# Two-layer transformer: decay attention, ternary feed-forward, rotary softmax attention, integer-weight feed-forward

A Trainium2 kernel in Tile, and a series of changes to it. Each change is traced through the code, then its result is given.

The kernel runs 4096 tokens through two layers and passes data between phases in DRAM tiles such as `x1`, `s0`, `s1` and `xnT_d`. Layer 1's attention walks 32 units (batch, group of four heads, half of the queries) in steps of a software pipeline: `top` finds each query's maximum score, `turn_max` lays the negated maxima along the free dimension, and `LAG` steps behind `expo` forms the exponentials, which `weigh` applies to the values one step later. Between them, generator chains from `heads_in` and `wo_out` project the next heads and the outputs, eight advances to a chain, four on each step, through the one-slot PSUM tag `acc1`. Tile orders every access behind the accesses it depends on and gives each tag its slots. `manual_schedule` keeps the tensor engine in the order of the code, and `keep_in_program_order` does so for single instructions on other engines.

## The inputs

The reference program's inputs, by name, type and shape:

~~~text
L0_attn_x: float32 [4, 1024, 512]
L0_attn_Wqkv: float32 [512, 1536]
L0_attn_bqkv: float32 [1536]
L0_attn_Wout: float32 [512, 512]
L0_attn_bout: float32 [512]
L0_attn_slopes: float32 [16]
L0_ffn_w_fc: float32 [2048, 512]
L0_ffn_w_proj: float32 [512, 2048]
L1_attn_wq: float32 [512, 512]
L1_attn_wk: float32 [512, 512]
L1_attn_wv: float32 [512, 512]
L1_attn_wo: float32 [512, 512]
L1_ffn_wq_gate: int32 [1408, 512]
L1_ffn_s_gate: float32 [1408]
L1_ffn_wq_up: int32 [1408, 512]
L1_ffn_s_up: float32 [1408]
L1_ffn_wq_down: int32 [512, 1408]
L1_ffn_s_down: float32 [512]
~~~

## The kernel

This version passes the check below. Parts that the changes do not touch are left out, as marked.

~~~python
import math
from collections import deque
from contextlib import ExitStack
import numpy as np
import concourse.bass as bass
import concourse.tile as tile
from concourse import mybir
from concourse.masks import make_identity
from concourse._compat import with_exitstack
F32 = mybir.dt.float32
F32R = mybir.dt.float32r
I32 = mybir.dt.int32
AF = mybir.ActivationFunctionType
ALU = mybir.AluOpType
AX = mybir.AxisListType
P = 128
B, N, D = 4, 1024, 512
NT = B * N
H, HD = 16, 32
KD = D // P
NTILE = NT // P
BLK = 512
TPB = BLK // P
NBLK = NT // BLK
# ... lines 25 to 27 left out
QEPS = 1e-6
@with_exitstack
def kernel_body(ctx, tc, ins, out):
    nc = tc.nc
    PSUM = bass.MemoryType.PSUM
    const = ctx.enter_context(tc.tile_pool(name="const", bufs=1))
    dram = ctx.enter_context(tc.tile_pool(name="dram", bufs=1, space=bass.MemoryType.DRAM))
# ... lines 35 to 37 left out
    def big(name):
        return psum.tile([P, 2, 512], F32, tag="big", name=name)
    def acc(name):
        return psum.tile([P, 512], F32, tag="acc", name=name)
    def tr(name):
        return psum.tile([P, 4, P], F32, tag="tr", name=name)
    x1 = dram.tile([NT, D], F32, tag="x1", name="x1")
    x1_t = x1.rearrange("(t p) d -> t p d", p=P)
    s0 = dram.tile([NT, D], F32, tag="s0", name="s0")
    s0_t = s0.rearrange("(t p) d -> t p d", p=P)
    ident = const.tile([P, P], F32, tag="ident", name="ident")
    make_identity(nc, ident)
    ones = const.tile([P, P], F32, tag="ones", name="ones")
    nc.vector.memset(ones, 1.0)
    eps5 = const.tile([P, 1], F32, tag="eps5", name="eps5")
    nc.vector.memset(eps5, 1e-5)
    eps6 = const.tile([P, 1], F32, tag="eps6", name="eps6")
    nc.vector.memset(eps6, 1e-6)
    onesr = const.tile([P, P], F32R, tag="onesr", name="onesr")
    nc.vector.tensor_copy(onesr, ones)
    xpool = ctx.enter_context(tc.tile_pool(name="xn", bufs=2, reuse_waits="tile"))
    def xpair(name):
        return [xpool.tile([P, KD, BLK], F32, tag=f"xp{n}", name=f"{name}_{n}") for n in range(2)]
    es1 = ExitStack()
    w0 = es1.enter_context(tc.tile_pool(name="w0", bufs=1, reuse_waits="tile"))
    shared = ("wk", "wq", "wv", "wo")
    def shared_tile(tag, name):
        return w0.tile([P, KD, D], F32, tag=tag, name=name)
    layer0 = ctx.enter_context(ExitStack())
    st0 = [const.tile([P, TPB, 4], F32, tag=f"st0_{i}", name=f"st0_{i}") for i in range(NBLK)]
    st1 = const.tile([P, NTILE, 2], F32, tag="st1", name="st1")
    shift = const.tile([P, NTILE], F32, tag="shift", name="shift")
    one_i = const.tile([P, TPB], I32, tag="one_i", name="one_i")
    nc.vector.memset(one_i, 1)
    xnT_d = [dram.tile([KD, P, N], F32, tag=f"xnT{b}", name=f"xnT_d{b}") for b in range(B)]
    xp0_d = [
        [dram.tile([KD, P, BLK], F32, tag=f"xp0_{i}_{m}", name=f"xp0_d{i}_{m}") for m in range(2)]
        for i in range(NBLK)
    ]
    more_d = dram.tile([NBLK, BLK], F32, tag="more", name="more_d")
    def moments(pool, src, dst, name, pinned=False):
        n = src.shape[1] // 512
        bs = pool.tile([P, n, 6], F32, tag=f"bs{n}", name=f"bs_{name}")
        for c in range(n):
            seen = nc.vector.bn_stats(bs[:, c, :], src[:, c * 512 : (c + 1) * 512])
            if pinned:
                tc.keep_in_program_order(seen)
        nc.vector.bn_aggr(dst, bs.rearrange("p c s -> p (c s)"))
    def inv_std(v, eps):
        nc.scalar.activation(v, v, AF.Sqrt, bias=eps)
        nc.vector.reciprocal(v, v)
    def root(v, eps, pool, name, pinned=False):
        n = v.shape[1]
        w = pool.tile([P, 3, n], F32, tag="rw", name=f"rw_{name}")
        bits = pool.tile([P, n], I32, tag="rb", name=f"rb_{name}")
# ... lines 93 to 105 left out
    def norm1(blk, pool):
        ts = slice(blk * TPB, (blk + 1) * TPB)
        root(st1[:, ts, 1], 1e-5, pool, f"n{blk}", True)
        nc.vector.scalar_tensor_tensor(
            shift[:, ts], st1[:, ts, 0], -1.0, st1[:, ts, 1], ALU.mult, ALU.mult
        )
    def transpose_to(dst, src, name, on_scalar):
        t = tr(f"tr_{name}")
        for k in range(4):
            nc.tensor.transpose(t[:, k, :], src[:, k * P : (k + 1) * P], ident)
        if on_scalar:
            nc.scalar.copy(dst, t)
        else:
            nc.vector.tensor_copy(dst, t)
    NH0 = FF0 // P
    f0w = layer0.enter_context(tc.tile_pool(name="f0w", bufs=1, reuse_waits="tile"))
    f0s = layer0.enter_context(tc.tile_pool(name="f0s", bufs=2, reuse_waits="tile"))
# ... lines 123 to 127 left out
    wpj = [f0w.tile([P, D], F32R, tag=f"wpj{c}", name=f"wpj{c}") for c in range(wpj0)]
# ... lines 129 to 135 left out
    gam = {n: f0w.tile([P, 4], F32, tag=f"gam_{n}", name=f"gam_{n}") for n in chunks}
    part0 = {n: f0w.tile([P, NH0], F32, tag=f"part_{n}", name=f"part_{n}") for n in chunks}
    def raw0(n, c, use):
        w = f0s.tile([P, D], F32, tag="raw", name=f"raw_{n}{c}_{use}")
        tc.keep_in_program_order(nc.sync.dma_start(out=w, in_=chunks[n][c]))
        return w
    def magnitude(n, c, w):
        tc.keep_in_program_order(
            nc.vector.tensor_reduce(
                part0[n][:, c : c + 1], w, AX.X, ALU.add, apply_absolute_value=True
            )
        )
    def thresholds(n):
        tot = tr(f"tot_{n}")[:, 0, :]
        nc.tensor.matmul(tot[:, :NH0], lhsT=ones, rhs=part0[n], start=True, stop=True)
        g = gam[n]
        nc.vector.tensor_reduce(g[:, 0:1], tot[:, :NH0], AX.X, ALU.add)
        nc.vector.tensor_scalar(g[:, 0:1], g[:, 0:1], 1.0 / (FF0 * D), None, ALU.mult)
        nc.vector.tensor_scalar(g[:, 1:2], g[:, 0:1], QEPS, 0.5, ALU.add, ALU.mult)
        nc.vector.tensor_scalar(g[:, 2:3], g[:, 1:2], -1.0, None, ALU.mult)
        nc.vector.tensor_scalar(g[:, 3:4], g[:, 0:1], 0.5, None, ALU.mult)
    def ternary(n, c, w):
# ... lines 158 to 162 left out
        neg = f0s.tile([P, D], F32, tag="neg", name=f"neg_{n}{c}", bufs=1)
# ... lines 164 to 180 left out
    def ffn_in(blk):
        xparts[blk] = xpair(f"xp_{blk}")
        for m in range(2):
            tc.keep_in_program_order(
                nc.sync.dma_start(out=xparts[blk][m], in_=xp0_d[blk][m].rearrange("k p n -> p k n"))
            )
    with ExitStack() as es:
        psum = es.enter_context(
            tc.tile_pool(name="psum0", bufs=2, space=PSUM, reuse_waits="tile")
        )
        wp = es.enter_context(tc.tile_pool(name="a0w", bufs=1, reuse_waits="tile"))
        p2 = es.enter_context(tc.tile_pool(name="a0", bufs=2, reuse_waits="tile"))
        xt = {}
        def load_x(blk):
            for i in range(TPB):
                t = blk * TPB + i
                xt[t] = p2.tile([P, D], F32, tag="x", name=f"x0_{t}", bufs=4)
                nc.sync.dma_start(out=xt[t], in_=x_t[t])
# ... lines 199 to 204 left out
        bqk = wp.tile([P, 8], F32, tag="bqk", name="bqk")
# ... lines 206 to 213 left out
        slb = wp.tile([P, H], F32, tag="slb", name="slb")
        nc.sync.dma_start(out=slb, in_=ins["slopes"].partition_broadcast(P))
        slp = wp.tile([P, 4], F32, tag="slp", name="slp")
        nc.sync.dma_start(out=slp, in_=ins["slopes_p"])
        bdmask = wp.tile([P, P], F32, tag="bdmask", name="bdmask")
        nc.sync.dma_start(out=bdmask, in_=ins["c_bdmask"])
        kj = wp.tile([P, 1], F32, tag="kj", name="kj")
# ... lines 221 to 223 left out
        wout = wp.tile([P, KD, D], F32, tag="wout", name="wout")
        nc.sync.dma_start(out=wout, in_=ins["Wout"].rearrange("(k p) n -> p k n", p=P))
        dec = wp.tile([P, H, P], F32, tag="dec", name="dec")
        qdec = held[0][:, 3 * D :].rearrange("p (g i) -> p g i", i=P)
        kdec = wp.tile([P, H], F32, tag="kdec", name="kdec")
        blkdec = wp.tile([P, 4], F32, tag="blkdec", name="blkdec")
        state = [wp.tile([P, TPB + 1, P], F32, tag=f"st{g}", name=f"state{g}") for g in range(4)]
        xnTs, vs, oTs = {}, {}, {}
        mores = {}
        def moments0(blk):
            st = st0[blk]
            for i in range(TPB):
                t = blk * TPB + i
                moments(p2, xt[t], st[:, i, 0:2], f"a{t}", True)
            nc.vector.tensor_copy(st[:, :, 2], st[:, :, 1])
            inv_std(st[:, :, 1], eps5)
            xnTs[blk] = p2.tile([P, KD, BLK], F32, tag="xnT", name=f"xnT0_{blk}")
            norms0(blk)
        def norms0(blk):
            st = st0[blk]
            nc.vector.tensor_tensor(st[:, :, 3], st[:, :, 1], st[:, :, 1], ALU.mult)
            nc.vector.tensor_tensor(st[:, :, 3], st[:, :, 3], st[:, :, 2], ALU.mult)
            inv_std(st[:, :, 3], eps6)
            nc.gpsimd.dma_start(out=more_d[blk].rearrange("(i p) -> p i", p=P), in_=st[:, :, 3])
        def scale(blk):
            more = mores[blk] = p2.tile([P, BLK], F32, tag="s", name=f"more_{blk}")
            tc.keep_in_program_order(
                nc.sync.dma_start(out=more, in_=more_d[blk].partition_broadcast(P))
            )
            for k in range(KD):
                x = xnTs[blk][:, k, :]
                tc.keep_in_program_order(nc.gpsimd.tensor_tensor(x, x, more, ALU.mult))
        def split(blk, k):
            x = xnTs[blk][:, k, :]
            hi = p2.tile([P, BLK], F32, tag="xn", name=f"hi_{blk}_{k}")
            tc.keep_in_program_order(nc.scalar.copy(hi.bitcast(F32R), x))
            tc.keep_in_program_order(
                nc.vector.tensor_tensor(x.bitcast(F32R), x, hi, ALU.subtract)
            )
            for m, part in enumerate((hi, x)):
                tc.keep_in_program_order(nc.gpsimd.dma_start(out=xp0_d[blk][m][k], in_=part))
        def turn0(blk, i):
            st = st0[blk]
            t = blk * TPB + i
            xn = p2.tile([P, D], F32, tag="xn", name=f"xn0_{t}")
            nc.vector.tensor_scalar(
                xn, xt.pop(t), st[:, i, 0:1], st[:, i, 1:2], ALU.subtract, ALU.mult
            )
            transpose_to(xnTs[blk][:, :, i * P : (i + 1) * P], xn, f"x0_{t}", True)
        def values(blk, i):
            if i == 0:
                vs[blk] = p2.tile([P, TPB, D], F32, tag="v", name=f"v0_{blk}")
            a = acc(f"v0ps_{blk}_{i}")
            for k in range(KD):
                nc.tensor.matmul(
                    a, lhsT=xnTs[blk][:, k, i * P : (i + 1) * P], rhs=wqkv[k][:, 2 * D : 3 * D],
                    start=(k == 0), stop=(k == KD - 1),
                )
            nc.vector.tensor_tensor(vs[blk][:, i, :], a, vb, ALU.add)
        def output(blk, i):
# ... lines 284 to 289 left out
            s = p2.tile([P, D], F32, tag="s", name=f"s0_{blk}_{i}")
            nc.vector.tensor_tensor(s, a, boutb, ALU.add)
            nc.sync.dma_start(out=s0_t[blk * TPB + i], in_=s)
        def project(blk, g):
            nm = f"{blk}_{g}"
            qT = p2.tile([P, BLK], F32, tag="qT", name=f"qT0_{nm}")
            kT = p2.tile([P, BLK], F32, tag="kT", name=f"kT0_{nm}")
# ... lines 297 to 306 left out
            qd = p2.tile([P, TPB, P], F32, tag="qd", name=f"qd0_{nm}")
# ... lines 308 to 312 left out
        def used(blk):
            return TPB if blk % 2 == 0 else TPB - 1
        def turn_k(blk, g, kT):
# ... lines 316 to 320 left out
            kd = p2.tile([P, TPB, P], F32, tag="kd", name=f"kd0_{nm}", bufs=1)
# ... lines 322 to 351 left out
        def scores(blk, g, qT, kT):
# ... lines 353 to 363 left out
            for pair in range(2):
                pt = p2.tile([P, 2, TPB, P], F32, tag="pt", name=f"pt0_{nm}_{pair}", bufs=3)
# ... lines 366 to 373 left out
        def outs(blk, g, qd, pts):
# ... lines 375 to 392 left out
            oTs[blk, g] = p2.tile([P, BLK], F32, tag="oT", name=f"oT0_{nm}", bufs=6)
# ... lines 394 to 396 left out
        xnTs[0] = p2.tile([P, KD, BLK], F32, tag="xnT", name="xnT0_0")
        for i in range(TPB + 1):
            if i < TPB:
                bs = p2.tile([P, 1, 6], F32, tag="bs1", name=f"bs_a{i}")
# ... lines 401 to 412 left out
        with tc.tile_pool(name="decw", bufs=1) as dp:
            cst = dp.tile([P, 3, P], F32, tag="cst", name="cst")
# ... lines 415 to 470 left out
    with ExitStack() as es:
        pp = es.enter_context(
            tc.tile_pool(name="psumf0", bufs=1, space=PSUM, reuse_waits="tile")
        )
        p2 = es.enter_context(tc.tile_pool(name="f0", bufs=2, reuse_waits="tile"))
        def tr0(name):
            return pp.tile([P, KD, P], F32, tag="tr", name=name)
        hparts, sums, mvs, x1s, xnTp = {}, {}, {}, {}, {}
        for c in range(wpj0, NH0):
            wpj.append(p2.tile([P, D], F32R, tag=f"wpj{c}", name=f"wpj{c}", bufs=1))
        rows = p2.tile([P, D], F32, tag="rows", name="rows", bufs=1)
        before = None
        def hidden(blk, c):
            nonlocal before
            xp = xparts[blk]
            a = pp.tile([P, BLK], F32, tag="fc", name=f"fc_{blk}_{c}", bufs=2)
# ... lines 487 to 492 left out
            h = p2.tile([P, BLK], F32, tag="h", name=f"h_{blk}_{c}", bufs=3)
            nc.scalar.activation(h, a, AF.Gelu, scale=gam["fc"][:, 0:1])
            hp = [
                p2.tile([P, BLK], F32R, tag=f"hp{n}", name=f"hp{n}_{blk}_{c}", bufs=10)
# ... lines 497 to 499 left out
            sq = p2.tile([P, BLK], F32, tag="sq", name=f"sq_{blk}_{c}")
            nc.scalar.activation(sq, h, AF.Square)
            nc.vector.tensor_tensor(hp[1], h, hp[0].bitcast(F32), ALU.subtract)
            if c == 0:
                sums[blk] = p2.tile([P, 2, BLK], F32, tag="sums", name=f"sums_{blk}")
# ... lines 505 to 513 left out
        def stats(blk):
# ... lines 515 to 522 left out
            mv = mvs[blk] = p2.tile([P, 4, TPB], F32, tag="mv", name=f"mv_{blk}")
# ... lines 524 to 532 left out
        def proj(blk, i, c):
            t = blk * TPB + i
            if c == 0:
                ds[i] = pp.tile([P, D], F32, tag="pj", name=f"pj_{t}", bufs=5)
            for n in range(2):
                nc.tensor.matmul(
                    ds[i], lhsT=hparts[blk, c][n][:, i * P : (i + 1) * P], rhs=wpj[c],
                    start=(c == 0 and n == 0), stop=(c == NH0 - 1 and n == 1),
                )
        def gate(blk, i):
            t = blk * TPB + i
            mv = mvs[blk]
            last = blk == NBLK - 1 and i >= 2
            x = p2.tile([P, D], F32, tag="xl" if last else "xr", name=f"x0r_{t}")
            nc.sync.dma_start(out=x, in_=x_t[t])
            s = p2.tile([P, D], F32, tag="sl" if last else "s", name=f"s0_{t}")
            nc.sync.dma_start(out=s, in_=s0_t[t])
            sc = mv[:, 3, i : i + 1]
            y = p2.tile([P, D], F32, tag="y", name=f"y0_{t}")
            nc.vector.scalar_tensor_tensor(y, rows, mv[:, 0, i : i + 1], ds.pop(i), ALU.mult, ALU.add)
            th = x1s[t] = p2.tile([P, D], F32, tag="th", name=f"th0_{t}", bufs=5)
            nc.scalar.activation(th, y, AF.Tanh, scale=sc)
            nc.vector.scalar_tensor_tensor(th, th, 1.0, y, ALU.add, ALU.mult)
            nc.vector.scalar_tensor_tensor(th, th, sc, s, ALU.mult, ALU.mult)
            add, queue = (nc.vector, nc.gpsimd) if blk == NBLK - 1 else (nc.gpsimd, nc.sync)
            add.tensor_tensor(th, th, x, ALU.add)
            queue.dma_start(out=x1_t[t], in_=th)
            moments(p2, th, st1[:, t, :], f"c{t}")
        def turn_out(blk, i):
            t = blk * TPB + i
            if i == 0:
                xnTp[blk] = p2.tile([P, KD, BLK], F32, tag="xnTp", name=f"xnTp_{blk}", bufs=1)
            xn = p2.tile([P, D], F32, tag="xn", name=f"xn1_{t}")
            nc.scalar.activation(
                xn, x1s.pop(t), AF.Identity, bias=shift[:, t : t + 1], scale=st1[:, t, 1:2]
            )
            tp = tr0(f"tr_x1_{t}")
            for k in range(KD):
                nc.tensor.transpose(tp[:, k, :], xn[:, k * P : (k + 1) * P], ident)
            nc.scalar.copy(xnTp[blk][:, :, i * P : (i + 1) * P], tp)
            if i == TPB - 1:
                b, h = divmod(blk, 2)
                nc.sync.dma_start(
                    out=xnT_d[b].rearrange("k p n -> p k n")[:, :, h * BLK : (h + 1) * BLK],
                    in_=xnTp.pop(blk),
                )
        es.enter_context(tc.manual_schedule(engines={mybir.EngineType.PE}))
        W = {}
# ... lines 581 to 618 left out
    s1 = dram.tile([NT, D], F32, tag="s1", name="s1")
    s1_t = s1.rearrange("(t p) d -> t p d", p=P)
    sg, su, sg2, sgu = [
        const.tile([P, NH1], F32, tag=n, name=n) for n in ("sg", "su", "sg2", "sgu")
# ... lines 623 to 627 left out
    w1 = es1.enter_context(tc.tile_pool(name="a1w", bufs=1, reuse_waits="tile"))
# ... lines 629 to 635 left out
    def weight(stage, pool, pinned=False):
# ... lines 637 to 639 left out
        if n == "down":
            src = ins["wq_downT"][c * P : (c + 1) * P, :].rearrange("p (k n) -> p k n", n=P)
        else:
            src = ins[f"wq_{n}T"][:, c * P : (c + 1) * P].rearrange("(k p) n -> p k n", p=P)
        load = nc.sync.dma_start(out=q, in_=src)
        j = m // 4
        if j not in fours:
            tag = quads[j] if j < len(quads) else f"wf{j}"
            fours[j] = pool.tile([P, KD, D], F32, tag=tag, name=f"wf{j}")
        w = ws[n, c] = fours[j][:, m % 4, :].bitcast(F32R).rearrange("p (k n) -> p k n", n=P)
        if pinned:
            tc.keep_in_program_order(load)
        def less():
            op = nc.vector.tensor_scalar(w, q, -128.0, None, ALU.add)
            if pinned:
                tc.keep_in_program_order(op)
        return less
    def parts1(blk, stage, pinned=False):
        b, h = divmod(blk, 2)
        xp = [a.bitcast(F32R) for a in xpair(f"xp1_{blk}")]
        for k in range(KD):
            xs = stage(f"xs_{blk}_{k}")
            each = [
                nc.sync.dma_start(out=xs, in_=xnT_d[b][k, :, h * BLK : (h + 1) * BLK]),
                nc.scalar.copy(xp[0][:, k, :], xs),
                nc.vector.tensor_tensor(
                    xp[1][:, k, :], xs, xp[0][:, k, :].bitcast(F32), ALU.subtract
                ),
            ]
            if pinned:
                for op in each:
                    tc.keep_in_program_order(op)
        return xp
    with ExitStack() as es:
        wp = es.enter_context(tc.tile_pool(name="a1c", bufs=1, reuse_waits="tile"))
        p2 = es.enter_context(tc.tile_pool(name="a1", bufs=2, reuse_waits="tile"))
        def ring(name):
            return pp.tile([P, 2, 512], F32, tag="ring", name=name, bufs=3)
        def acc1(name):
            return pp.tile([P, 512], F32, tag="acc1", name=name)
        TB = N // P
        QKS = 1.0 / math.sqrt(HD)
        xnTs, heads = {}, {}
        def load1(b):
            xnTs[b] = xpair(f"xnT1_{b}")
            for h in range(2):
                load = nc.sync.dma_start(
                    out=xnTs[b][h],
                    in_=xnT_d[b].rearrange("k p n -> p k n")[:, :, h * BLK : (h + 1) * BLK],
                )
                if b:
                    tc.keep_in_program_order(load)
        load1(0)
        cs = w1.tile([P, 2, N], F32, tag="cs", name="cs")
        nc.sync.dma_start(out=cs, in_=ins["c_rope"])
        twice = []
        second = wp.tile([P, 1], F32, tag="second", name="second")
        nc.sync.dma_start(out=second, in_=ins["c_second"])
        partner = []
        for i in range(2):
            m2 = wp.tile([P, TPB, P], F32, tag=f"m2_{i}", name=f"m2_{i}")
            nc.gpsimd.memset(m2, 0.0)
            twice.append(m2)
            rr = wp.tile([P, 512], F32, tag=f"rr_{i}", name=f"rr_{i}")
            nc.gpsimd.memset(rr, 0.0)
            partner.append(rr)
        def cols4(out, lhsT, rhs, start, stop):
            for r0 in range(0, P, HD):
                nc.tensor.matmul(
                    out[r0 : r0 + HD, :], lhsT=lhsT[:, r0 : r0 + HD], rhs=rhs,
                    start=start, stop=stop,
                )
        def late(i):
            t = NTILE - TPB + i
            x = p2.tile([P, D], F32, tag="x", name=f"x1_{t}", bufs=1)
            tc.keep_in_program_order(nc.sync.dma_start(out=x, in_=x1_t[t]))
            xn = p2.tile([P, D], F32, tag="xn", name=f"xn1_{t}", bufs=1)
            tc.keep_in_program_order(
                nc.scalar.activation(
                    xn, x, AF.Identity, bias=shift[:, t : t + 1], scale=st1[:, t, 1:2]
                )
            )
            return xn
        def late_turn(i, xn):
            cols = slice((TB - TPB + i) * P, (TB - TPB + i + 1) * P)
            tp = acc1(f"tr_x1_l{i}").rearrange("p (k c) -> p k c", c=P)
            for k in range(KD):
                nc.tensor.transpose(tp[:, k, :], xn[:, k * P : (k + 1) * P], ident)
            xt = p2.tile([P, KD, P], F32, tag="xt", name=f"xt_l{i}", bufs=1)
            nc.scalar.copy(xt, tp)
            nc.sync.dma_start(out=xnT_d[B - 1].rearrange("k p n -> p k n")[:, :, cols], in_=xt)
        def heads_in(b, g, bank):
            nm = f"{b}_{g}"
            v = p2.tile([P, TB, P], F32, tag="v", name=f"v1_{nm}", bufs=3)
            kT = p2.tile([P, N], F32, tag="wkT", name=f"wkT1_{nm}", bufs=3)
            qT = p2.tile([P, N], F32, tag="wqT", name=f"wqT1_{nm}", bufs=3)
            heads[b, g] = v, kT, qT
            def turned(n, dst, half):
                xnT = xnTs[b][half]
                a = bank(f"{n}1_{nm}_{half}")
                for k in range(KD):
                    for j in range(2):
                        part = slice(j * 256, (j + 1) * 256)
                        cols4(
                            a[:, part], W[n][:, k, g * P : (g + 1) * P], xnT[:, k, part], k == 0 and j == 0, k == KD - 1 and j == 1,
                        )
                        if k < KD - 1 or j == 0:
                            yield
                cols = slice(half * 512, (half + 1) * 512)
                raw = p2.tile([P, 512], F32, tag="raw", name=f"raw_{n}_{nm}_{half}")
                nc.scalar.copy(raw, a)
                rr = partner[half]
                for r0 in range(0, P, HD):
                    for d0, s0 in ((r0, r0 + HD // 4), (r0 + HD // 4, r0)):
                        nc.sync.dma_start(
                            out=rr[d0 : d0 + HD // 4, :], in_=raw[s0 : s0 + HD // 4, :]
                        )
                nc.vector.tensor_tensor(dst[:, cols], a, cs[:, 0, cols], ALU.mult)
                nc.gpsimd.tensor_tensor(rr, rr, cs[:, 1, cols], ALU.mult)
                nc.gpsimd.tensor_tensor(dst[:, cols], dst[:, cols], rr, ALU.add)
                yield
            def straight(half):
                xnT = xnTs[b][half]
                a = bank(f"v1ps_{nm}_{half}")
                for i in range(TPB):
                    for k in range(KD):
                        cols4(
                            a[:, i * P : (i + 1) * P], xnT[:, k, i * P : (i + 1) * P],
                            W["wv"][:, k, g * P : (g + 1) * P], k == 0, k == KD - 1,
                        )
                        if k % 2 and (k < KD - 1 or i < TPB - 1):
                            yield
                nc.scalar.copy(
                    v[:, half * TPB : (half + 1) * TPB, :], a.rearrange("p (c e) -> p c e", e=P)
                )
                yield
            return [turned(n, dst, half) for n, dst in (("wk", kT), ("wq", qT)) for half in range(2)] + [
                straight(half) for half in range(2)
            ]
        def total(z, part, kb, n):
            for h in range(4):
                nc.tensor.matmul(
                    z[h * HD : (h + 1) * HD, :], lhsT=ones[:, :HD], rhs=part[:, h, :],
                    start=(kb == 0), stop=(kb == n - 1),
                )
        def divide(u, yr, z):
            b, g, qh = u
            zs = p2.tile([P, 512], F32, tag="zs", name=f"zs_{b}_{g}_{qh}", bufs=1)
            nc.scalar.copy(zs, z)
            yT = p2.tile([P, 512], F32, tag=f"yT{qh}", name=f"yT_{b}_{g}_{qh}", bufs=5 + qh)
            for c in range(TPB):
                cols = slice(c * P, (c + 1) * P)
                nc.vector.reciprocal(zs[:, cols], zs[:, cols])
            nc.gpsimd.tensor_tensor(yT, yr, zs, ALU.mult)
            yTs[b][g, qh] = yT
        def wo_out(b, qh, yT, bank):
            def chain(i):
# ... lines 797 to 807 left out
                so = p2.tile([P, D], F32, tag="so", name=f"so_{b}_{i}")
# ... lines 809 to 813 left out
        def spread(name):
            nonlocal spots
            spots += 1
            return ring(name)[:, 0, :] if spots % 2 else acc1(name)
        def advance(parts):
            nonlocal chain
            for _ in range(parts):
                if chain is not None:
                    next(chain)
        def top(u, j, pair, mx):
            b, g, qh = units[u]
            _, kT, qT = heads[b, g]
            qt, n = j // 2, j % 2
            sq = ring(f"sq_{u}_{j}_{pair}")
            q0 = qh * 512 + qt * P
            for hh in range(2):
                r = slice((2 * pair + hh) * HD, (2 * pair + hh + 1) * HD)
                nc.tensor.matmul(
                    sq[:, hh, :], lhsT=qT[r, q0 : q0 + P],
                    rhs=kT[r, n * 512 : (n + 1) * 512], start=True, stop=True,
                )
            nc.vector.tensor_reduce(mx[:, qt, 2 * pair : 2 * pair + 2, n], sq, AX.X, ALU.max)
        def turn_max(u):
            tp = ring(f"tr_m_{u}")[:, 0, :] if u == nu - 1 else acc1(f"tr_m_{u}")
            for i in range(TPB):
                nc.tensor.transpose(tp[:, i * P : (i + 1) * P], twice[u % 2][:, i, :], ident)
            mf = p2.tile([P, 512], F32, tag="mf", name=f"mf_{u}", bufs=1)
            nc.scalar.copy(mf, tp)
            mh = p2.tile([P, 512], F32R, tag="mh", name=f"mh_{u}", bufs=1)
            nc.scalar.copy(mh, mf)
            mTs[u] = p2.tile([P, 512], F32R, tag="mT", name=f"mT_{u}")
            nc.vector.scalar_tensor_tensor(
                mTs[u], mh.bitcast(F32), second, mf, ALU.mult, ALU.add
            )
        def expo(u, kb, pT):
            b, g, qh = units[u]
            _, kT, qT = heads[b, g]
            sks = [ring(f"sk_{u}_{kb}_{pair}") for pair in range(2)]
            for h in range(4):
                r = slice(h * HD, (h + 1) * HD)
                nc.tensor.matmul(
                    sks[h // 2][:, h % 2, :], lhsT=kT[r, kb * P : (kb + 1) * P],
                    rhs=qT[r, qh * 512 : (qh + 1) * 512], start=True, stop=False,
                )
            for h in range(4):
                r = slice(h * HD, h * HD + 2)
                nc.tensor.matmul(
                    sks[h // 2][:, h % 2, :], lhsT=onesr[r, :], rhs=mTs[u][r, :],
                    start=False, stop=True,
                )
            for pair in range(2):
                nc.scalar.activation(
                    pT[:, 2 * pair : 2 * pair + 2, :], sks[pair], AF.Exp, scale=QKS
                )
        def weigh(u, kb, pT, y):
            v = heads[units[u][0], units[u][1]][0]
            for h in range(4):
                r = slice(h * HD, (h + 1) * HD)
                nc.tensor.matmul(
                    y[r, :], lhsT=v[:, kb, r], rhs=pT[:, h, :],
                    start=(kb == 0), stop=(kb == TB - 1),
                )
        loaded = None
        def exps(e):
            if not 0 <= e < TB * nu:
                return
            u, kb = divmod(e, TB)
            pT = pTs[e] = p2.tile([P, 4, 512], F32, tag="pT", name=f"pT_{e}", bufs=3)
            expo(u, kb, pT)
            if u == nu - 2:
                return
            k0 = TB // 2 if u == nu - 1 else 0
            add = nc.vector if e + LAG >= TB * nu else nc.gpsimd
            if kb == k0 + 1:
                parts[u] = p2.tile([P, 4, 512], F32, tag="part", name=f"part_{u}")
                add.tensor_tensor(parts[u], pTs[e - 1], pT, ALU.add)
            elif kb > k0:
                add.tensor_tensor(parts[u], parts[u], pT, ALU.add)
        def raw1(name):
            return p2.tile([P, 512], F32, tag="raw", name=name)
        es.enter_context(tc.manual_schedule(engines={mybir.EngineType.PE}))
        units = [(b, g, qh) for b in range(B) for g in range(4) for qh in range(2)]
        nu, LAG = len(units), TB + 2
        yTs = {b: {} for b in range(B)}
        chain = None
        with tc.tile_pool(name="psumst", bufs=1, space=PSUM, reuse_waits="tile") as ps:
            banks = [ps.tile([P, 512], F32, tag=f"b{i}", name=f"first_{i}") for i in range(8)]
            firsts = [banks[i] for i in (0, 1, 5, 7, 4, 3)]
            for m, c in enumerate(heads_in(0, 0, lambda name: firsts.pop(0))):
                chain = c
                advance(8)
                if m == 3:
                    norm1(NBLK - 1, p2)
        pp = es.enter_context(
            tc.tile_pool(name="psuma", bufs=1, space=PSUM, reuse_waits="tile")
        )
        must, spare = deque(), deque()
        mx, mTs, pTs, ys, parts, lates, soon = {}, {}, {}, {}, {}, {}, {}
        for s in range(TB * nu + LAG + 1):
            e = s - LAG
            if s % (2 * TB) == 0 and s < TB * nu:
                assert not must
                n = s // (2 * TB) + 1
                if n < 4 * B:
                    b, g = divmod(n, 4)
                    must.extend(heads_in(b, g, acc1))
                    if g == 3 and b + 1 < B:
                        load1(b + 1)
                left = 2
            if s in soon and s < TB * nu:
                spare.extend(wo_out(*soon.pop(s), acc1))
            if s % 2 == 0:
                chain = None
                if spare and left and s < TB * nu:
                    chain = spare.popleft()
                    left -= 1
                elif must:
                    chain = must.popleft()
            if s == 2 * TB:
                W["wo"] = shared_tile("wo", "wo")
                tc.keep_in_program_order(
                    nc.sync.dma_start(
                        out=W["wo"], in_=ins["woT"].rearrange("(k p) n -> p k n", p=P)
                    )
                )
            if s % 4 == 0 and s // 4 < TPB:
                lates[s + 2] = s // 4, late(s // 4)
            if s < TB * nu:
                u, j = divmod(s, TB)
                if j == 0:
                    mx[u] = p2.tile([P, TPB, 4, 2], F32, tag="mx", name=f"mx_{u}")
                for pair in range(2):
                    top(u, j, pair, mx[u])
                if j == TB - 1:
                    m2 = twice[u % 2].rearrange("p q (h c) -> p q h c", c=HD)
                    for c in range(2):
                        nc.vector.tensor_reduce(m2[:, :, :, c], mx[u], AX.X, ALU.max, negate=True)
                    del mx[u]
            late_exp = s >= TB * nu
            if late_exp:
                exps(e)
            if 1 <= e <= TB * nu:
                u, kb = divmod(e - 1, TB)
                if kb == 0:
                    ys[u] = pp.tile([P, 512], F32, tag="y", name=f"y_{u}")
                weigh(u, kb, pTs[e - 1], ys[u])
                if u >= nu - 2:
                    if kb == 0:
                        z_last = acc1(f"z_{u}")
                    if u < nu - 1 or kb < TB // 2:
                        total(z_last, pTs[e - 1], kb, TB)
                pTs.pop(e - 2, None)
                if kb == TB - 1:
                    yr = p2.tile([P, 512], F32, tag="yr", name=f"yr_{u}", bufs=1)
                    nc.scalar.copy(yr, ys[u])
                    ys[u] = yr
                    if u == nu - 2:
                        divide(units[u], ys.pop(u), z_last)
                        soon[s] = units[u][0], units[u][2], yTs[B - 1]
            held = 0
            zu = (s - 4) // TB - 2
            if s % TB == 0 and 0 < s <= TB * nu:
                turn_max(s // TB - 1)
            elif s % TB == 4 and 0 <= zu < nu - 2:
                z = ring(f"z_{zu}")[:, 0, :] if zu == nu - 3 else acc1(f"z_{zu}")
                total(z, parts.pop(zu), 0, 1)
                divide(units[zu], ys.pop(zu), z)
                b, g, qh = units[zu]
                if g == 3:
                    soon[s + 4] = b, qh, yTs[b]
            elif s in lates:
                late_turn(*lates.pop(s))
            else:
                held = 1
                advance(1)
            if not late_exp:
                exps(e)
            advance(4 - held)
            if TB * nu - 12 <= s < TB * nu:
                nxt = weight(raw1, w0, True)
                if loaded:
# ... lines 995 to 1009 left out
    def ffn1_slots():
        pp = es1.enter_context(
            tc.tile_pool(name="psumf1", bufs=1, space=PSUM, reuse_waits="tile")
        )
        wp = es1.enter_context(tc.tile_pool(name="f1w", bufs=1, reuse_waits="tile"))
        p2 = es1.enter_context(tc.tile_pool(name="f1", bufs=2, reuse_waits="tile"))
        es1.enter_context(tc.manual_schedule(engines={mybir.EngineType.PE}))
        def stage(name):
            return p2.tile([P, 512], F32, tag="stage", name=name, bufs=6)
# ... lines 1019 to 1021 left out
        sdb = wp.tile([P, D], F32, tag="sdb", name="sdb")
        nc.sync.dma_start(out=sdb, in_=ins["s_down"].partition_broadcast(P))
        hparts, ds = {}, {}
        def gated(blk, c, xp):
            gu = []
            for n in ("gate", "up"):
                a = pp.tile([P, BLK], F32, tag="gu", name=f"{n}_{blk}_{c}", bufs=3)
# ... lines 1029 to 1035 left out
            h = p2.tile([P, BLK], F32, tag="h", name=f"h1_{blk}_{c}", bufs=3)
# ... lines 1037 to 1039 left out
            hp = [
                p2.tile([P, BLK], F32R, tag=f"hp{n}", name=f"hp1{n}_{blk}_{c}", bufs=10)
# ... lines 1042 to 1046 left out
        def down(blk, i, c):
            if c == 0:
                ds[i] = pp.tile([P, D], F32, tag="dn", name=f"dn_{blk}_{i}", bufs=5)
            w = ws["down", c].rearrange("p k n -> p (k n)")
            for n in range(2):
                nc.tensor.matmul(
                    ds[i], lhsT=hparts[blk, c][n][:, i * P : (i + 1) * P], rhs=w,
                    start=(c == 0 and n == 0), stop=(c == NH1 - 1 and n == 1),
                )
        def gate(blk, i):
            t = blk * TPB + i
            s = p2.tile([P, D], F32, tag="s", name=f"s1_{t}", bufs=4)
            nc.sync.dma_start(out=s, in_=s1_t[t])
            x = p2.tile([P, D], F32, tag="x", name=f"x2_{t}", bufs=4)
            nc.sync.dma_start(out=x, in_=x1_t[t])
            z = p2.tile([P, D], F32, tag="z", name=f"z1_{t}", bufs=4)
            th = p2.tile([P, D], F32, tag="th", name=f"th1_{t}", bufs=4)
# ... lines 1064 to 1074 left out
        most = const.tile([P, len(order)], F32, tag="most", name="most")
        for g in range(NH1 * NBLK + 2 + 2 * TPB):
# ... lines 1077 to 1097 left out
            if m == len(order):
                over = const.tile([P, 1], F32, tag="over", name="over")
                nc.vector.tensor_reduce(over, most, AX.X, ALU.max)
            if m == len(order) + 2:
                tot = pp.tile([P, BLK], F32, tag="gu", name="tr_over", bufs=3)[0:1, :P]
                nc.tensor.transpose(tot, over, ident)
                top = const.tile([1, 1], F32, tag="top", name="top")
                nc.vector.tensor_reduce(top, tot, AX.X, ALU.max)
                nc.vector.tensor_scalar(top, top, 4095.5, None, ALU.is_gt)
                again = const.tile([1, 1], I32, tag="again", name="again")
                nc.vector.tensor_copy(again, top)
        return again
    def ffn1_whole():
        nonlocal psum
        psum = es1.enter_context(
            tc.tile_pool(name="psum1w", bufs=2, space=PSUM, reuse_waits="tile")
        )
        wp = es1.enter_context(tc.tile_pool(name="f1ww", bufs=1, reuse_waits="tile"))
        p2 = es1.enter_context(tc.tile_pool(name="f1wp", bufs=2, reuse_waits="tile"))
        sg = wp.tile([P, NH1], F32, tag="sg", name="sgw")
        nc.sync.dma_start(out=sg, in_=ins["s_gate"])
        su = wp.tile([P, NH1], F32, tag="su", name="suw")
        nc.sync.dma_start(out=su, in_=ins["s_up"])
        sdb = wp.tile([P, D], F32, tag="sdb", name="sdbw")
        nc.sync.dma_start(out=sdb, in_=ins["s_down"].partition_broadcast(P))
        sg2 = wp.tile([P, NH1], F32, tag="sg2", name="sg2w")
        nc.vector.tensor_scalar(sg2, sg, 0.5, None, ALU.mult)
        sgu = wp.tile([P, NH1], F32, tag="sgu", name="sguw")
        nc.vector.tensor_tensor(sgu, sg2, su, ALU.mult)
        wg, wu, wd = [], [], []
        def weight(n, c, src, lst):
            q = p2.tile([P, KD, P], I32, tag="wint", name=f"{n}_int{c}w", bufs=4)
            nc.sync.dma_start(out=q, in_=src)
            w = wp.tile([P, KD, P], F32, tag=f"w{n}{c}", name=f"w{n}{c}w")
            nc.vector.tensor_scalar(w, q, -128.0, None, ALU.add)
            lst.append(w)
# ... lines 1134 to 1142 left out
        def prep2(blk):
            for i in range(TPB):
                t = blk * TPB + i
                x2[t] = p2.tile([P, D], F32, tag="x", name=f"x2_{t}w", bufs=8)
                nc.sync.dma_start(out=x2[t], in_=x1_t[t])
            xnT = p2.tile([P, KD, BLK], F32, tag="xnT", name=f"xnT2_{blk}w")
            for i in range(TPB):
                t = blk * TPB + i
                xn = p2.tile([P, D], F32, tag="xn", name=f"xn2_{t}w")
# ... lines 1152 to 1159 left out
        def gated(blk, xnT):
            hs = []
            for c in range(NH1):
# ... lines 1163 to 1169 left out
                h = p2.tile([P, BLK], F32, tag="h", name=f"h1_{blk}_{c}w", bufs=13)
# ... lines 1171 to 1177 left out
        def down(blk, hs):
            for i in range(TPB):
                t = blk * TPB + i
                s = p2.tile([P, D], F32, tag="s", name=f"s1_{t}w")
# ... lines 1182 to 1188 left out
                z = p2.tile([P, D], F32, tag="z", name=f"z1_{t}w")
                nc.vector.tensor_tensor(z, d, sdb, ALU.mult)
                th = p2.tile([P, D], F32, tag="th", name=f"th1_{t}w")
# ... lines 1192 to 1208 left out
def _constants():
# ... lines 1210 to 1212 left out
    decay = np.stack([np.maximum(diff, 0), diff >= 0, np.broadcast_to(j, (P, P))], 1).astype(f32)
    bdmask = (j[:, None] // HD == j[None, :] // HD).astype(f32)
    kj = (P - j).astype(f32)[:, None]
    half, quarter = HD // 2, HD // 4
    inv = (f32(1.0) / f32(10000.0) ** (np.arange(0, HD, 2, dtype=f32) / f32(HD))).astype(f32)
    ang = np.arange(N, dtype=f32)[:, None] * inv[None, :]
    rope = np.zeros((P, 2, N), f32)
    for f in range(P):
        i = f % HD
        if i >= half:
            rope[f, 0] = 1.0
            continue
        low = i < quarter
        rope[f, 0] = np.cos(ang[:, i])
        rope[f, 1] = -np.sin(ang[:, i]) if low else np.sin(ang[:, i])
    second = -(j % HD == 1).astype(f32)[:, None]
    return {"c_decay": decay, "c_bdmask": bdmask, "c_kj": kj, "c_second": second, "c_rope": rope}
def kernel(
    L0_attn_x, L0_attn_Wqkv, L0_attn_bqkv, L0_attn_Wout, L0_attn_bout, L0_attn_slopes,
    L0_ffn_w_fc, L0_ffn_w_proj, L1_attn_wq, L1_attn_wk, L1_attn_wv, L1_attn_wo,
    L1_ffn_wq_gate, L1_ffn_s_gate, L1_ffn_wq_up, L1_ffn_s_up, L1_ffn_wq_down, L1_ffn_s_down,
):
    import concourse.bacc as bacc
    from concourse.bass_utils import run_bass_kernel_spmd
    a = np.asarray
    bqkv = a(L0_attn_bqkv)
    given = {
        "x": a(L0_attn_x).reshape(NT, D),
        "Wqkv": a(L0_attn_Wqkv),
        "bqk": bqkv[: 2 * D].reshape(8, P).T,
        "bv": bqkv[2 * D :],
        "Wout": a(L0_attn_Wout),
        "bout": a(L0_attn_bout),
        "slopes": a(L0_attn_slopes),
        "slopes_p": np.repeat(a(L0_attn_slopes), HD).reshape(4, P).T,
        "w_fcT": a(L0_ffn_w_fc).T,
        "w_projT": a(L0_ffn_w_proj).T,
        "wqT": a(L1_attn_wq).T,
        "wkT": a(L1_attn_wk).T,
        "wvT": a(L1_attn_wv).T,
        "woT": a(L1_attn_wo).T,
        "wq_gateT": a(L1_ffn_wq_gate).T,
        "wq_upT": a(L1_ffn_wq_up).T,
        "wq_downT": a(L1_ffn_wq_down).T,
        "s_gate": a(L1_ffn_s_gate).reshape(NH1, P).T,
        "s_up": a(L1_ffn_s_up).reshape(NH1, P).T,
        "s_down": a(L1_ffn_s_down),
        **_constants(),
    }
    nc = bacc.Bacc("TRN2", target_bir_lowering=False, num_devices=1)
    arrays, ins = {}, {}
    for name, v in given.items():
        v = np.ascontiguousarray(v)
        arrays[f"in_{name}"] = v
        ins[name] = nc.dram_tensor(
            f"in_{name}", v.shape, mybir.dt.from_np(v.dtype), kind="ExternalInput"
        ).ap()
    out = nc.dram_tensor("out", (NT, D), F32, kind="ExternalOutput").ap()
    with tile.TileContext(nc) as tc:
        kernel_body(tc, ins, out)
    r = run_bass_kernel_spmd(nc, [arrays], core_ids=[0])
    return r.results[0]["out"].reshape(B, N, D)
~~~

## The check

Each version is built for the chip and then run in the instruction-level simulator with its race detector on. The run must end, and the outputs must be finite and agree with the reference within bounds. A version can fail by a data race (a PSUM bank conflict among them), a semaphore race, a deadlock, NaN or inf, wrong values, a read of memory that it has not written, or a refusal by the build. The simulator fills memory that was never written with NaN and refuses most reads of bytes that still belong to an earlier tile. Tile gives a tile its slot at its first write; tiles of one tag take their slots in the order in which the code first writes them, while other ready work may be reordered; a deadlock over slots is found when the kernel is built.

## Change 1, to the kernel above

This one passes the check and is taken as given; some later changes start from it.

~~~diff
--- before.py
+++ after.py
@@ -53,6 +53,8 @@
     nc.vector.memset(eps5, 1e-5)
     eps6 = const.tile([P, 1], F32, tag="eps6", name="eps6")
     nc.vector.memset(eps6, 1e-6)
+    less128 = const.tile([P, 1], F32, tag="less128", name="less128")
+    nc.vector.memset(less128, -128.0)
     onesr = const.tile([P, P], F32R, tag="onesr", name="onesr")
     nc.vector.tensor_copy(onesr, ones)
     xpool = ctx.enter_context(tc.tile_pool(name="xn", bufs=2, reuse_waits="tile"))
@@ -693,8 +695,6 @@
         cs = w1.tile([P, 2, N], F32, tag="cs", name="cs")
         nc.sync.dma_start(out=cs, in_=ins["c_rope"])
         twice = []
-        second = wp.tile([P, 1], F32, tag="second", name="second")
-        nc.sync.dma_start(out=second, in_=ins["c_second"])
         partner = []
         for i in range(2):
             m2 = wp.tile([P, TPB, P], F32, tag=f"m2_{i}", name=f"m2_{i}")
@@ -837,14 +837,8 @@
             tp = ring(f"tr_m_{u}")[:, 0, :] if u == nu - 1 else acc1(f"tr_m_{u}")
             for i in range(TPB):
                 nc.tensor.transpose(tp[:, i * P : (i + 1) * P], twice[u % 2][:, i, :], ident)
-            mf = p2.tile([P, 512], F32, tag="mf", name=f"mf_{u}", bufs=1)
-            nc.scalar.copy(mf, tp)
-            mh = p2.tile([P, 512], F32R, tag="mh", name=f"mh_{u}", bufs=1)
-            nc.scalar.copy(mh, mf)
             mTs[u] = p2.tile([P, 512], F32R, tag="mT", name=f"mT_{u}")
-            nc.vector.scalar_tensor_tensor(
-                mTs[u], mh.bitcast(F32), second, mf, ALU.mult, ALU.add
-            )
+            nc.scalar.copy(mTs[u], tp)
         def expo(u, kb, pT):
             b, g, qh = units[u]
             _, kT, qT = heads[b, g]
@@ -946,9 +940,15 @@
                     top(u, j, pair, mx[u])
                 if j == TB - 1:
                     m2 = twice[u % 2].rearrange("p q (h c) -> p q h c", c=HD)
-                    for c in range(2):
-                        nc.vector.tensor_reduce(m2[:, :, :, c], mx[u], AX.X, ALU.max, negate=True)
-                    del mx[u]
+                    w = p2.tile([P, TPB, 4, 2], F32, tag="m1", name=f"m1_{u}")
+                    nc.vector.tensor_reduce(
+                        w[:, :, :, 0], mx.pop(u), AX.X, ALU.max, negate=True
+                    )
+                    for out, sign in ((w[:, :, :, 1], -1.0), (m2[:, :, :, 0], 1.0)):
+                        nc.scalar.activation(
+                            out.bitcast(F32R), w[:, :, :, 0], AF.Copy, scale=sign
+                        )
+                    nc.vector.tensor_reduce(m2[:, :, :, 1], w, AX.X, ALU.add)
             late_exp = s >= TB * nu
             if late_exp:
                 exps(e)
@@ -1225,8 +1225,7 @@
         low = i < quarter
         rope[f, 0] = np.cos(ang[:, i])
         rope[f, 1] = -np.sin(ang[:, i]) if low else np.sin(ang[:, i])
-    second = -(j % HD == 1).astype(f32)[:, None]
-    return {"c_decay": decay, "c_bdmask": bdmask, "c_kj": kj, "c_second": second, "c_rope": rope}
+    return {"c_decay": decay, "c_bdmask": bdmask, "c_kj": kj, "c_rope": rope}
 def kernel(
     L0_attn_x, L0_attn_Wqkv, L0_attn_bqkv, L0_attn_Wout, L0_attn_bout, L0_attn_slopes,
     L0_ffn_w_fc, L0_ffn_w_proj, L1_attn_wq, L1_attn_wk, L1_attn_wv, L1_attn_wo,
~~~

## Change 2, on top of change 1

~~~diff
--- before.py
+++ after.py
@@ -695,9 +695,12 @@
         cs = w1.tile([P, 2, N], F32, tag="cs", name="cs")
         nc.sync.dma_start(out=cs, in_=ins["c_rope"])
         twice = []
+        turned_d = [
+            dram.tile([8, 512], F32, tag=f"turned{i}", name=f"turned_d{i}") for i in range(2)
+        ]
         partner = []
         for i in range(2):
-            m2 = wp.tile([P, TPB, P], F32, tag=f"m2_{i}", name=f"m2_{i}")
+            m2 = wp.tile([P, TPB, HD], F32, tag=f"m2_{i}", name=f"m2_{i}")
             nc.gpsimd.memset(m2, 0.0)
             twice.append(m2)
             rr = wp.tile([P, 512], F32, tag=f"rr_{i}", name=f"rr_{i}")
@@ -728,7 +731,7 @@
             xt = p2.tile([P, KD, P], F32, tag="xt", name=f"xt_l{i}", bufs=1)
             nc.scalar.copy(xt, tp)
             nc.sync.dma_start(out=xnT_d[B - 1].rearrange("k p n -> p k n")[:, :, cols], in_=xt)
-        def heads_in(b, g, bank):
+        def heads_in(b, g, bank, queues={}):
             nm = f"{b}_{g}"
             v = p2.tile([P, TB, P], F32, tag="v", name=f"v1_{nm}", bufs=3)
             kT = p2.tile([P, N], F32, tag="wkT", name=f"wkT1_{nm}", bufs=3)
@@ -746,12 +749,13 @@
                         if k < KD - 1 or j == 0:
                             yield
                 cols = slice(half * 512, (half + 1) * 512)
-                raw = p2.tile([P, 512], F32, tag="raw", name=f"raw_{n}_{nm}_{half}")
+                raw = p2.tile([P, 512], F32, tag="raw", name=f"raw_{n}_{nm}_{half}", bufs=3)
                 nc.scalar.copy(raw, a)
                 rr = partner[half]
                 for r0 in range(0, P, HD):
-                    for d0, s0 in ((r0, r0 + HD // 4), (r0 + HD // 4, r0)):
-                        nc.sync.dma_start(
+                    swaps = (r0, r0 + HD // 4), (r0 + HD // 4, r0)
+                    for queue, (d0, s0) in zip(queues.get((n, half), (nc.sync, nc.sync)), swaps):
+                        queue.dma_start(
                             out=rr[d0 : d0 + HD // 4, :], in_=raw[s0 : s0 + HD // 4, :]
                         )
                 nc.vector.tensor_tensor(dst[:, cols], a, cs[:, 0, cols], ALU.mult)
@@ -834,11 +838,19 @@
                 )
             nc.vector.tensor_reduce(mx[:, qt, 2 * pair : 2 * pair + 2, n], sq, AX.X, ALU.max)
         def turn_max(u):
-            tp = ring(f"tr_m_{u}")[:, 0, :] if u == nu - 1 else acc1(f"tr_m_{u}")
-            for i in range(TPB):
-                nc.tensor.transpose(tp[:, i * P : (i + 1) * P], twice[u % 2][:, i, :], ident)
-            mTs[u] = p2.tile([P, 512], F32R, tag="mT", name=f"mT_{u}")
-            nc.scalar.copy(mTs[u], tp)
+            mt = p2.tile([P, TPB, HD], F32, tag="mt", name=f"mt_{u}")
+            nc.vector.transpose(
+                mt.rearrange("p q c -> p (q c)"), twice[u % 2].rearrange("p q c -> p (q c)")
+            )
+            at = turned_d[u % 2]
+            to = at.rearrange("c (q i b) -> i c q b", q=TPB, i=4)
+            for i in range(4):
+                nc.sync.dma_start(out=to[i], in_=mt[i * HD : i * HD + 8])
+            mTs[u] = p2.tile([P, 512], F32, tag="mT", name=f"mT_{u}")
+            for h in range(4):
+                nc.sync.dma_start(
+                    out=mTs[u][h * HD : h * HD + 2, :], in_=at[2 * h : 2 * h + 2, :]
+                )
         def expo(u, kb, pT):
             b, g, qh = units[u]
             _, kT, qT = heads[b, g]
@@ -852,7 +864,7 @@
             for h in range(4):
                 r = slice(h * HD, h * HD + 2)
                 nc.tensor.matmul(
-                    sks[h // 2][:, h % 2, :], lhsT=onesr[r, :], rhs=mTs[u][r, :],
+                    sks[h // 2][:, h % 2, :], lhsT=onesr[r, :], rhs=mTs[u][r, :].bitcast(F32R),
                     start=False, stop=True,
                 )
             for pair in range(2):
@@ -884,16 +896,22 @@
             elif kb > k0:
                 add.tensor_tensor(parts[u], parts[u], pT, ALU.add)
         def raw1(name):
-            return p2.tile([P, 512], F32, tag="raw", name=name)
+            return p2.tile([P, 512], F32, tag="raw", name=name, bufs=3)
         es.enter_context(tc.manual_schedule(engines={mybir.EngineType.PE}))
         units = [(b, g, qh) for b in range(B) for g in range(4) for qh in range(2)]
-        nu, LAG = len(units), TB + 2
+        nu, LAG = len(units), TB + 4
         yTs = {b: {} for b in range(B)}
         chain = None
         with tc.tile_pool(name="psumst", bufs=1, space=PSUM, reuse_waits="tile") as ps:
             banks = [ps.tile([P, 512], F32, tag=f"b{i}", name=f"first_{i}") for i in range(8)]
             firsts = [banks[i] for i in (0, 1, 5, 7, 4, 3)]
-            for m, c in enumerate(heads_in(0, 0, lambda name: firsts.pop(0))):
+            queues = {
+                ("wk", 0): (nc.sync, nc.scalar),
+                ("wk", 1): (nc.sync, nc.gpsimd),
+                ("wq", 0): (nc.sync, nc.scalar),
+                ("wq", 1): (nc.sync, nc.gpsimd),
+            }
+            for m, c in enumerate(heads_in(0, 0, lambda name: firsts.pop(0), queues)):
                 chain = c
                 advance(8)
                 if m == 3:
@@ -910,7 +928,12 @@
                 n = s // (2 * TB) + 1
                 if n < 4 * B:
                     b, g = divmod(n, 4)
-                    must.extend(heads_in(b, g, acc1))
+                    two = (nc.sync, nc.gpsimd) if s == 0 else (nc.sync, nc.sync)
+                    must.extend(
+                        heads_in(
+                            b, g, acc1, {(w, h): two for w in ("wk", "wq") for h in range(2)}
+                        )
+                    )
                     if g == 3 and b + 1 < B:
                         load1(b + 1)
                 left = 2
@@ -939,7 +962,7 @@
                 for pair in range(2):
                     top(u, j, pair, mx[u])
                 if j == TB - 1:
-                    m2 = twice[u % 2].rearrange("p q (h c) -> p q h c", c=HD)
+                    m2 = twice[u % 2][:, :, :8].rearrange("p q (h c) -> p q h c", c=2)
                     w = p2.tile([P, TPB, 4, 2], F32, tag="m1", name=f"m1_{u}")
                     nc.vector.tensor_reduce(
                         w[:, :, :, 0], mx.pop(u), AX.X, ALU.max, negate=True
@@ -971,10 +994,10 @@
                         divide(units[u], ys.pop(u), z_last)
                         soon[s] = units[u][0], units[u][2], yTs[B - 1]
             held = 0
-            zu = (s - 4) // TB - 2
+            zu = (s - 6) // TB - 2
             if s % TB == 0 and 0 < s <= TB * nu:
                 turn_max(s // TB - 1)
-            elif s % TB == 4 and 0 <= zu < nu - 2:
+            if s % TB == 6 and 0 <= zu < nu - 2:
                 z = ring(f"z_{zu}")[:, 0, :] if zu == nu - 3 else acc1(f"z_{zu}")
                 total(z, parts.pop(zu), 0, 1)
                 divide(units[zu], ys.pop(zu), z)
~~~

The change turns the maxima with a vector-engine transpose and a DRAM round trip through `turned_d`, raises `LAG` by two, and spreads the swap DMAs over several queues. Two things are to be checked: whether the block transpose and both DMA sets put each query's pair in its `mTs[u]` rows before `expo` reads them, and whether each `acc1`, `parts` and `heads` tile is free when the shifted steps need it.

`nc.vector.transpose` turns each 32 by 32 block on its own, as the Trainium skill's VectorE page states. `m2` is zeroed whole and filled in columns 0 to 7, so `mt[i*32 + c, q, b]` is `m2[i*32 + b, q, c]`. The store through `to[i]` puts it at `at[c, q*128 + i*32 + b]`, the query's own column. The loads of `at[2 * h : 2 * h + 2, :]` then fill rows `h*32` and `h*32 + 1`, which `expo` reads. Tile orders each hop by its accesses. `turn_max(u)` stands at step 8u+8, the first `expo` at 8u+12.

Every chain of the step loop makes four advances on an even step and four on the next, so no chain holds `acc1` when an even step begins. The `total` at `s % TB == 6` precedes `advance(4 - held)`; unit 29's takes `ring`, because `z_last` holds `acc1` from step 253. `turn_max` takes no bank.

For unit u the step of that `total` is 8u+22. `parts[u]` is last added to at 8u+19 and `yr` copied at 8u+20. `parts[u+2]` begins at 8u+29, so two slots serve. Head group n is last read at 16n+28, and group n+3, which takes its slots, starts at 16n+32.

Verdict: it passes the check.

Result: the version passed the check.

## Change 3, on top of change 1

~~~diff
--- before.py
+++ after.py
@@ -652,9 +652,12 @@
         if pinned:
             tc.keep_in_program_order(load)
         def less():
-            op = nc.vector.tensor_scalar(w, q, -128.0, None, ALU.add)
             if pinned:
-                tc.keep_in_program_order(op)
+                tc.keep_in_program_order(
+                    nc.scalar.activation(w, q, AF.Identity, bias=less128)
+                )
+            else:
+                nc.vector.tensor_scalar(w, q, -128.0, None, ALU.add)
         return less
     def parts1(blk, stage, pinned=False):
         b, h = divmod(blk, 2)
@@ -940,15 +943,12 @@
                     top(u, j, pair, mx[u])
                 if j == TB - 1:
                     m2 = twice[u % 2].rearrange("p q (h c) -> p q h c", c=HD)
-                    w = p2.tile([P, TPB, 4, 2], F32, tag="m1", name=f"m1_{u}")
-                    nc.vector.tensor_reduce(
-                        w[:, :, :, 0], mx.pop(u), AX.X, ALU.max, negate=True
+                    m1 = p2.tile([P, TPB, 4], F32, tag="m1", name=f"m1_{u}")
+                    nc.vector.tensor_reduce(m1, mx.pop(u), AX.X, ALU.max, negate=True)
+                    nc.scalar.copy(m2[:, :, :, 0].bitcast(F32R), m1)
+                    nc.gpsimd.tensor_tensor(
+                        m2[:, :, :, 1], m1, m2[:, :, :, 0], ALU.subtract
                     )
-                    for out, sign in ((w[:, :, :, 1], -1.0), (m2[:, :, :, 0], 1.0)):
-                        nc.scalar.activation(
-                            out.bitcast(F32R), w[:, :, :, 0], AF.Copy, scale=sign
-                        )
-                    nc.vector.tensor_reduce(m2[:, :, :, 1], w, AX.X, ALU.add)
             late_exp = s >= TB * nu
             if late_exp:
                 exps(e)
@@ -972,7 +972,7 @@
                         soon[s] = units[u][0], units[u][2], yTs[B - 1]
             held = 0
             zu = (s - 4) // TB - 2
-            if s % TB == 0 and 0 < s <= TB * nu:
+            if s % TB == 1 and TB < s <= TB * nu + 1:
                 turn_max(s // TB - 1)
             elif s % TB == 4 and 0 <= zu < nu - 2:
                 z = ring(f"z_{zu}")[:, 0, :] if zu == nu - 3 else acc1(f"z_{zu}")
~~~

The change moves the pinned `less` to the scalar engine, forms the maximum's low part with a gpsimd subtract, and calls `turn_max` one step later. Two things are to be checked: whether `acc1` can give `turn_max` its bank at the step where it is now called, given the chains that use that tag, and whether both columns of `m2` are complete before the transposes read them.

The tag `acc1` has one slot, since `pp` is opened with `bufs=1`. The six chains that `heads_in(0, 1, acc1)` puts in `must` at step 0 use it in turn. Steps 0, 2, 4 and 6 take the four `turned` chains, so step 8 takes `straight(0)`. There `advance(1)` and `advance(4 - held)` make four of its eight advances: its bank `a` has the slot, with `i` = 0 and 1 computed.

Step 9 is odd and keeps that chain. `s % TB == 1` calls `turn_max(0)`, whose `acc1` tile needs the same slot for its transposes. The slot is released after `straight`'s `nc.scalar.copy`, which needs the matmuls of `i` = 2 and 3. Those are issued by the `advance` after `turn_max`, and `manual_schedule` keeps the tensor engine in code order.

Both columns of `m2` are issued at step 7, and Tile has the transposes wait for them, so that place holds. The circle remains: the transposes wait for the slot, the slot for the copy, the copy for the matmuls, and these stand behind the transposes.

Verdict: it deadlocks.

Result: the version deadlocked.

~~~text
DeadlockException: Deadlock detected!
Tile tr_m_0_9507 (needed by I-9508, InstMatmult from kernel.py::842) is waiting for a slot of tag 'acc1' of pool 'psuma' (bufs=1); all of that tag's slots are held by v1ps_0_1_0_9466.
If the tiles on a line above must be live at the same time, raise bufs= for their tag or give some of them another tag.
  line 1270, in kernel: with tile.TileContext(nc) as tc:
~~~

## Change 4, on top of change 2

~~~diff
--- before.py
+++ after.py
@@ -559,7 +559,11 @@
             add, queue = (nc.vector, nc.gpsimd) if blk == NBLK - 1 else (nc.gpsimd, nc.sync)
             add.tensor_tensor(th, th, x, ALU.add)
             queue.dma_start(out=x1_t[t], in_=th)
-            moments(p2, th, st1[:, t, :], f"c{t}")
+            if blk < NBLK - 1:
+                moments(p2, th, st1[:, t, :], f"c{t}")
+            elif i == TPB - 1:
+                for m in range(t - TPB + 1, t + 1):
+                    moments(p2, x1s[m], st1[:, m, :], f"c{m}", True)
         def turn_out(blk, i):
             t = blk * TPB + i
             if i == 0:
@@ -652,9 +656,12 @@
         if pinned:
             tc.keep_in_program_order(load)
         def less():
-            op = nc.vector.tensor_scalar(w, q, -128.0, None, ALU.add)
             if pinned:
-                tc.keep_in_program_order(op)
+                tc.keep_in_program_order(
+                    nc.scalar.activation(w, q, AF.Identity, bias=less128)
+                )
+            else:
+                nc.vector.tensor_scalar(w, q, -128.0, None, ALU.add)
         return less
     def parts1(blk, stage, pinned=False):
         b, h = divmod(blk, 2)
@@ -905,13 +912,7 @@
         with tc.tile_pool(name="psumst", bufs=1, space=PSUM, reuse_waits="tile") as ps:
             banks = [ps.tile([P, 512], F32, tag=f"b{i}", name=f"first_{i}") for i in range(8)]
             firsts = [banks[i] for i in (0, 1, 5, 7, 4, 3)]
-            queues = {
-                ("wk", 0): (nc.sync, nc.scalar),
-                ("wk", 1): (nc.sync, nc.gpsimd),
-                ("wq", 0): (nc.sync, nc.scalar),
-                ("wq", 1): (nc.sync, nc.gpsimd),
-            }
-            for m, c in enumerate(heads_in(0, 0, lambda name: firsts.pop(0), queues)):
+            for m, c in enumerate(heads_in(0, 0, lambda name: firsts.pop(0))):
                 chain = c
                 advance(8)
                 if m == 3:
~~~

The change defers the last block's `moments` to its final `gate` call with pinned statistics, moves the pinned `less` to the scalar engine, and returns the first swap DMAs to `nc.sync`. Two things are to be checked: whether the last block's four `th` tiles are still held in `x1s` when `moments` reads them, and whether the pinned vector and scalar orders leave no cycle with the `th` and `raw` slots.

`gate` stores each tile as `x1s[t]`, and `turn_out` removes it with `x1s.pop(t)`. For t = 28 to 31 `turn_out` would need `shift[:, t : t + 1]`, which `norm1(NBLK - 1, p2)` writes later in the code, in layer 1's section. Block 7's rows reach `xnT_d` through `late`, which reloads `x1_t[t]`. At the gate with `i == TPB - 1` the range therefore names 28 to 31, and all four tiles are in the dictionary, each finished by its vector add.

The tag `th` has five slots for 32 tiles, and tile 31 is the last, so holding 28 to 31 longer delays no other `th`. A pinned `bn_stats` waits for its `th`, for the one before it, and for a `bs1` slot that the `bn_aggr` two places earlier frees. That `bn_aggr` needs only its own statistics.

For `raw`, both callers ask for `bufs=3`. Load m+3 waits for activation m, which waits for load m and for the scalar instruction before it in the code. The first swaps fall back to `(nc.sync, nc.sync)` and stay ordered by `raw` and `rr`. All these waits point backwards.

Verdict: it passes the check.

Result: the version passed the check.

## Change 5, to the kernel above

~~~diff
--- before.py
+++ after.py
@@ -53,6 +53,8 @@
     nc.vector.memset(eps5, 1e-5)
     eps6 = const.tile([P, 1], F32, tag="eps6", name="eps6")
     nc.vector.memset(eps6, 1e-6)
+    less128 = const.tile([P, 1], F32, tag="less128", name="less128")
+    nc.vector.memset(less128, -128.0)
     onesr = const.tile([P, P], F32R, tag="onesr", name="onesr")
     nc.vector.tensor_copy(onesr, ones)
     xpool = ctx.enter_context(tc.tile_pool(name="xn", bufs=2, reuse_waits="tile"))
@@ -557,7 +559,11 @@
             add, queue = (nc.vector, nc.gpsimd) if blk == NBLK - 1 else (nc.gpsimd, nc.sync)
             add.tensor_tensor(th, th, x, ALU.add)
             queue.dma_start(out=x1_t[t], in_=th)
-            moments(p2, th, st1[:, t, :], f"c{t}")
+            if blk < NBLK - 1:
+                moments(p2, th, st1[:, t, :], f"c{t}")
+            elif i == TPB - 1:
+                for m in range(t - TPB + 1, t + 1):
+                    moments(p2, x1s[m], st1[:, m, :], f"c{m}", True)
         def turn_out(blk, i):
             t = blk * TPB + i
             if i == 0:
~~~

The change adds a constant `less128` that nothing reads, and defers the last block's `moments` calls to its final `gate` call, with their statistics kept in program order. Two things are to be checked: whether all four `th` tiles stay live in `x1s` within the tag's five slots until `moments` reads them, and whether the last block's `st1` columns are written before `norm1` and `late` use them.

The tag `th` has `bufs=5`, and the 32 tiles are first written in code order. Tile 31 needs tiles up to 26 released; 27 may keep the fifth slot beside 28 to 31. After 31 no index is left, so holding 28 to 31 until the last gate delays no `th`. They stay in `x1s`: `turn_out`, which pops, would read `shift` columns that `norm1(NBLK - 1, p2)` writes later in the code, and block 7 is reloaded from `x1_t` by `late` and turned by `late_turn`. `less128` costs one `memset` and one `[P, 1]` tile.

At `i == TPB - 1` the loop runs m from 28 to 31 and each `bn_aggr` writes `st1[:, m, :]`. The tag `bs1` has two slots: the pinned `bn_stats` of 30 waits for the `bn_aggr` of 28, which waits only for its own `bn_stats`.

`norm1` takes `st1[:, 28:32, :]` in layer 1's first chains and writes `shift`. `late` reads both at steps 0, 4, 8 and 12. Tile makes each read wait for the writes before it, so every column is filled before use.

Verdict: it passes the check.

Result: the version passed the check.
